# Transformer layer: LoRA embedding, attention, projection and routed low-rank feed-forward

A Trainium2 kernel in raw Bass, and a series of changes to it. Each change is traced through the code, then its result is given.

The kernel runs five phases over 16 tiles of 128 tokens: embedding with a LoRA term, query/key/value products, causal attention over 32 heads, output projection, and a feed-forward with a router over low-rank experts. Float32 operands of the products are split into a high and a low part, the scalar engine (in attention also the vector engine) copying the high part and the vector engine (sometimes gpsimd) subtracting it from the raw value, and `product3` sums three matmuls in PSUM. Each engine runs its own instruction stream, and within a phase counted semaphores order the hand-overs between engines and DMA queues. In `phase_ffn` sync loads the weights in turn into `w_raw[n % WB]` with `WB = 4`; scalar counts its copies on `w_high` and vector its subtractions on `w_split`. Tiles then alternate between two buffers, with tensor, scalar, vector and gpsimd waiting on per-tile counts.

## The inputs

The reference program's inputs, by name, type and shape:

~~~text
x: int32 [1, 2048]
mask_BS_i1_0: int32 [1, 2048]
mask_BS_i0_1: int32 [1, 2048]
L0_tok_weight: float32 [8000, 1024]
L0_tok_lora_A_cl: float32 [8000, 128]
L0_tok_lora_B_cl: float32 [128, 1024]
L0_tok_lora_A_lm: float32 [8000, 128]
L0_tok_lora_B_lm: float32 [128, 1024]
L0_tok_lora_A_cl_prime: float32 [8000, 128]
L0_tok_lora_B_cl_prime: float32 [128, 1024]
L0_attn_w_attn: float32 [1024, 3072]
L0_attn_b_attn: float32 [3072]
L0_attn_w_proj: float32 [1024, 1024]
L0_attn_b_proj: float32 [1024]
L0_ffn_base_W: float32 [1024, 1024]
L0_ffn_base_b: float32 [1024]
L0_ffn_router_W: float32 [15, 1024]
L0_ffn_router_b: float32 [15]
L0_ffn_A: float32 [8, 16, 1024]
L0_ffn_B: float32 [8, 1024, 16]
L0_ffn_expert_map: int32 [15]
~~~

## The kernel

This version passes the check below. Parts that the changes do not touch are left out, as marked.

~~~python
from contextlib import ExitStack
import numpy as np
import concourse.bass as bass
from concourse import mybir
F32 = mybir.dt.float32
F32R = mybir.dt.float32r
I32 = mybir.dt.int32
ALU = mybir.AluOpType
ACT = mybir.ActivationFunctionType
AX_X = mybir.AxisListType.X
P = 128
T = 2048
NT = T // P
D = 1024
KT = D // P
HALF = 512
V = 8000
R = 128
LORA = 3
TOK_SCALE = 2.0
EPS = 1e-5
H = 32
HD = D // H
VC = 2 * HD + 1
QG = 4
NG = NT // QG
ATT_SCALE = 1.0 / HD
CHUNK = 1024
MASKED = -1.0e36
E = 8
ER = 128
NR = 2 * E - 1
ZW = ER + NR + 1
FFN_SCALE = 2.0
WB = 4
# ... lines 36 to 41 left out
def after(eng, sem, value):
    if isinstance(value, int) and value <= 0:
        return
    eng.wait_ge(sem, value)
# ... lines 46 to 68 left out
def product3(pe, out, ah, al, bh, bl, start, stop):
    pe.matmul(out, ah, bh, start=start, stop=False)
    pe.matmul(out, ah, bl, start=False, stop=False)
    return pe.matmul(out, al, bh, start=False, stop=stop)
def wide(t):
    return t.bitcast(F32)
def phase_embed(nc, a, xh, xl, ident, ident_made):
    with ExitStack() as ctx:
        sb = lambda n, s, d=F32: ctx.enter_context(nc.sbuf_tensor(n, s, d))
        ps = lambda n, s: ctx.enter_context(nc.psum_tensor(n, s, F32))
        sem = lambda n: ctx.enter_context(nc.semaphore(n))
# ... lines 80 to 127 left out
        def _(sp):
            sp.dma_start(ids[:], a["ids"]).then_inc(ids_in, 16)
            sp.dma_start(lb_raw[:], a["lora_b"]).then_inc(lb_in, 16)
            def tile(i):
                for b in range(2):
                    t = 2 * i + b
                    after(sp, h_ready, t + 1)
                    sp.dma_start(a["h_dram"][bass.ds(t, 1)].rearrange("a p d -> (a p) d"), w_row[b][:]).then_inc(h_stored[b], 16)
            repeat(sp, NT // 2, tile)
            for b in range(2):
                sp.wait_ge(h_stored[b], 16 * NT // 2)
        @block.gpsimd
        def _(pool):
            passed = nc.alloc_semaphore("passed1")
# ... lines 142 to 163 left out
            def tile(i):
                for b in range(2):
                    t = 2 * i + b
                    if not last_tile(t):
                        gather_a(t + 1, 1 - b, i + b)
                    gather_w(t, b, i)
            repeat(pool, NT // 2, tile, 2)
        @block.vector
        def _(dve):
            passed = nc.alloc_semaphore("passed2")
# ... lines 174 to 232 left out
        def _(act):
            act.wait_ge(lb_in, 16)
            act.activation(lb_h[:], lb_raw[:], ACT.Copy).then_inc(lb_high, 1)
            def high_xt(t, b, col):
                after(act, xt_done, t + 1)
                act.activation(xh[:, :, bass.ds(col, P)], p_xt[b][:], ACT.Copy).then_inc(xt_high, 1)
            def high_at(t, b):
                act.wait_ge(at_done, t + 1)
                after(act, lora_done, 2 * (t - 1))
                act.activation(at_h[b][:], p_at[b], ACT.Copy).then_inc(at_high, 1)
            high_at(0, 0)
            def tile(i):
                for b in range(2):
                    t = 2 * i + b
                    if not last_tile(t):
                        high_at(t + 1, 1 - b)
                    act.wait_ge(var_ready, t + 1)
                    act.activation(sd[:, 1:2], sd[:, 0:1], ACT.Sqrt).then_inc(root_ready, 1)
                    if b == 1:
                        high_xt(t - 1, 0, (t - 1) * P)
                    elif not (isinstance(i, int) and i == 0):
                        high_xt(t - 1, 1, (t - 1) * P)
            repeat(act, NT // 2, tile, 2)
            high_xt(NT - 1, 1, (NT - 1) * P)
# ... lines 257 to 274 left out
            def tile(i):
                for b in range(2):
                    t = 2 * i + b
                    if not last_tile(t):
                        turn_a(t + 1, 1 - b, i + b)
                    pe.wait_ge(at_split, t + 1)
                    for c in range(2):
                        after(pe, h_ready if c else half_ready, t)
                        n = slice(c * HALF, (c + 1) * HALF)
                        for k in range(LORA):
                            last = product3(pe, p_lora[:, n], at_h[b][:, k, :], at_l[b][:, k, :],
                                            lb_h[:, k, n], lb_l[:, k, n], k == 0, k == LORA - 1)
                        last.then_inc(lora_done, 1)
                    if b == 1:
                        turn_x(t - 1, 0)
                    elif not (isinstance(i, int) and i == 0):
                        turn_x(t - 1, 1)
            repeat(pe, NT // 2, tile, 2)
            turn_x(NT - 1, 1)
def phase_qkv(nc, a, xh, xl, ident):
    with ExitStack() as ctx:
        sb = lambda n, s, d=F32: ctx.enter_context(nc.sbuf_tensor(n, s, d))
        ps = lambda n, s: ctx.enter_context(nc.psum_tensor(n, s, F32))
        sem = lambda n: ctx.enter_context(nc.semaphore(n))
        NB = T // HALF
        TB = HALF // P
# ... lines 301 to 329 left out
        block = ctx.enter_context(nc.Block())
        def staggered(eng, n, weights, results):
            weights(0, 0)
            def body(i):
                weights(i, 1)
                if not (isinstance(i, int) and i == 0):
                    results(i - 1, 2)
                results(i, 0)
                weights(i, 2)
                results(i, 1)
                if not (isinstance(i, int) and i == n - 1):
                    weights(i + 1, 0)
            repeat(eng, n, body, 2)
            results(n - 1, 2)
        @block.sync
        def _(sp):
            sp.dma_start(bias[:], a["b_qkv"]).then_inc(bias_in, 16)
            sp.dma_start(rows_raw[:], a["query_rows"]).then_inc(rows_in, 16)
            def store(i, b):
                for k in range(NB):
                    if b < 2:
                        sp.wait_ge(y_split, 2 * NB * i + NB * b + k + 1)
                        to = (bass.ds(i * P, P), slice(k * HALF, (k + 1) * HALF))
                        sp.dma_start(a[("qh", "kh")[b]][to], wide(y_h[k][:])).then_inc(qk_stored[k], 16)
                        sp.dma_start(a[("ql", "kl")[b]][to], wide(y_l[k][:])).then_inc(qk_stored[k], 16)
                    else:
                        sp.wait_ge(v_ready, NB * i + k + 1)
                        sp.dma_start(a["v_dram"][bass.ds(P // HD * i, P // HD), :, TB * k:TB * k + TB, :].rearrange("a p t d -> p a (t d)"),
                                     wide(v_out[k % 2][:]).rearrange("p a t d -> p a (t d)")).then_inc(v_stored[k % 2], 16)
            staggered(sp, KT, lambda i, b: None, store)
            sp.wait_ge(rows_rounded, 1)
            sp.dma_start(a["rows_dram"], wide(rows[:])).then_inc(rows_stored, 16)
            sp.wait_ge(rows_stored, 16)
            for k in range(NB):
                sp.wait_ge(qk_stored[k], 4 * 16 * KT)
            for k in range(2):
                sp.wait_ge(v_stored[k], 2 * 16 * KT)
        @block.gpsimd
        def _(pool):
            passed = nc.alloc_semaphore("passed_wq")
            def load(i, b):
                after_plainly(pool, passed, w_split, 3 * (i - 1) + b + 1)
                pool.dma_start(w_raw[b][:].rearrange("p k c -> p (k c)"),
                               a["w_qkv"][bass.ds(3 * i + b, 1)].rearrange("a p n -> (a p) n")).then_inc(w_in[b], 16)
            staggered(pool, KT, load, lambda i, b: None)
        @block.scalar
        def _(act):
            def weights(i, b):
                act.wait_ge(w_in[b], 16 * i + 16)
                after(act, y_done, NB * (3 * (i - 1) + b + 1))
                act.activation(w_h[b][:], w_raw[b][:], ACT.Copy).then_inc(w_high, 1)
            def results(i, b):
                for k in range(NB):
                    if b < 2:
                        act.wait_ge(y_biased, NB * (3 * i + b) + k + 1)
                        after(act, qk_stored[k], 32 * (2 * i + b))
                        act.activation(y_h[k][:], y[k % 2][:], ACT.Copy).then_inc(y_high, 1)
                    else:
                        act.wait_ge(vt_done, NB * i + k + 1)
                        after(act, v_stored[k % 2], 16 * (2 * i + k // 2))
                        act.activation(v_out[k % 2][:, :, :, 0:HD].rearrange("p a t d -> p t a d"), p_vt[k % 2][:].rearrange(
                            "p t (a d) -> p t a d", a=P // HD), ACT.Copy).then_inc(v_high, 1)
            staggered(act, KT, weights, results)
        @block.vector
        def _(dve):
            for k in range(2):
                dve.memset(wide(v_out[k][:, :, :, 2 * HD:VC]), 1.0).then_inc(v_ones, 1)
            dve.wait_ge(v_ones, 2)
            dve.wait_ge(rows_in, 16)
            dve.tensor_copy(rows[:], rows_raw[:]).then_inc(rows_rounded, 1)
            dve.wait_ge(bias_in, 16)
            def low_v(i, k):
                dve.wait_ge(v_high, NB * i + k + 1)
                dve.tensor_tensor(v_out[k % 2][:, :, :, HD:2 * HD].rearrange("p a t d -> p t a d"),
                                  p_vt[k % 2][:].rearrange("p t (a d) -> p t a d", a=P // HD),
                                  wide(v_out[k % 2][:, :, :, 0:HD].rearrange("p a t d -> p t a d")), ALU.subtract).then_inc(v_ready, 1)
            def weights(i, b):
                dve.wait_ge(w_high, 3 * i + b + 1)
                dve.tensor_tensor(w_l[b][:], w_raw[b][:], wide(w_h[b][:]), ALU.subtract).then_inc(w_split, 1)
            def results(i, b):
                for k in range(NB):
# ... lines 411 to 420 left out
                    if b < 2:
                        dve.wait_ge(y_high, 2 * NB * i + NB * b + k + 1)
                        dve.tensor_tensor(y_l[k][:], y[k % 2][:], wide(y_h[k][:]), ALU.subtract).then_inc(y_split, 1)
                    elif k:
                        low_v(i, k - 1)
# ... lines 426 to 429 left out
        def _(pe):
            def turn_v(i, k):
                pe.wait_ge(y_biased, NB * (3 * i + 2) + k + 1)
                after(pe, v_ready, NB * i + k - 1)
                for t in range(TB):
                    last = pe.transpose(p_vt[k % 2][:, t, :], y[k % 2][:, t * P:(t + 1) * P], ident[:])
                last.then_inc(vt_done, 1)
            def cols(i):
                for b in range(3):
                    g = 3 * i + b
                    pe.wait_ge(w_split, g + 1)
                    for k in range(NB):
                        after(pe, y_biased, NB * (g - 1) + k + 1)
                        n = slice(k * HALF, (k + 1) * HALF)
                        for c in range(KT):
                            last = product3(pe, p_y[k][:], w_h[b][:, c, :], w_l[b][:, c, :], xh[:, c, n], xl[:, c, n],
                                            c == 0, c == KT - 1)
                        last.then_inc(y_done, 1)
                        if b == 0 and not (isinstance(i, int) and i == 0):
                            turn_v(i - 1, k)
            repeat(pe, KT, cols, 2)
            for k in range(NB):
                turn_v(KT - 1, k)
class HeadPlan:
    LAG = 6
    RAW = 8
    RING = 10
    def __init__(self):
# ... lines 458 to 470 left out
        cost = [min(CHUNK, self.width(x) - x[3]) // P for x in scores]
        timed = [(sum(cost[:i]) * (n - 2) // sum(cost), x) for i, x in enumerate(scores)]
        self.last_piece = [max(t for t, x in timed if x[1] == u) for u in range(NG)]
        for u in range(NG):
            timed.append((min(self.last_piece[u] + 3, n - 1) + 0.1, ("shift", u)))
            at = self.ends[u] + self.LAG + 2
            timed.append((at % n + 0.5, ("output", u, at // n)))
        assert max(self.last_piece) <= n - 3
        self.items = [(int(t), x) for t, x in sorted(timed, key=lambda y: y[0])]
        self.high = ["A" if i % 2 else "D" for i in range(n)]
        self.low = ["D" if i in (4, 9, 17, 21, 30) else "P" for i in range(n)]
    def width(self, x):
        return P * (QG * self.groups[x[1]] + x[2] + 1)
    def present(self, h):
        first, last = isinstance(h, int) and h == 0, isinstance(h, int) and h == H - 1
        return [(t, x) for t, x in self.items
                if not (first and x[0] == "output" and x[2]) and not (last and x[0] != "output")]
    def period(self, h):
        late = sum(1 for _, x in self.items if x[0] == "output" and x[2])
        own = [(0, x) for x in self.ahead] if isinstance(h, int) and h == -1 else self.present(h)
# ... lines 491 to 507 left out
def phase_attention(nc, a, o, ident):
    plan = HeadPlan()
    N = len(plan.slots)
    NI = len(plan.items)
    assert NI % 2 == 0 and N % plan.RING == 0 and N % plan.RAW == 0 and N % 2 == 0 and NG % 2 == 0 and len(plan.ahead) % 2 == 0
    BF16 = mybir.dt.bfloat16
    ROWS = 3 * HD
    OC = 80
    MID = HALF // 2
    DELTAS = NT
    with ExitStack() as ctx:
        sb = lambda n, s, d=F32: ctx.enter_context(nc.sbuf_tensor(n, s, d))
        ps = lambda n, s: ctx.enter_context(nc.psum_tensor(n, s, F32))
        sem = lambda n: ctx.enter_context(nc.semaphore(n))
# ... lines 522 to 566 left out
        block = ctx.enter_context(nc.Block())
        def heads(eng, body):
            for h in range(2):
                body(h, h % 3)
            with eng.Fori(0, (H - 5) // 3) as i:
                for b in range(3):
                    body(i * 3 + (2 + b), (2 + b) % 3)
            for h in range(H - 3, H):
                body(h, h % 3)
        def count(kinds, kind, h, s):
            return kinds.count(kind) * h + kinds[:s + 1].count(kind)
        def high_ready(eng, h, s):
            eng_high = {"A": high_a, "D": high_d}[plan.high[s]]
            after(eng, eng_high, count(plan.high, plan.high[s], h, s))
        def low_ready(eng, h, s):
            eng_low = {"P": low_p, "D": low_d}[plan.low[s]]
            after(eng, eng_low, count(plan.low, plan.low[s], h, s))
        def exists(h):
            return not isinstance(h, int) or h >= 0
        def masked_columns(g, k):
            return P * max(0, k - QG * g)
        @block.sync
        def _(sp):
            sp.dma_start(slopes[:], a["slopes"]).then_inc(slopes_in, 16)
            sp.dma_start(key_rows[ROWS:ROWS + 4, :], a["key_rows"]).then_inc(key_rows_in, 16)
            passed = nc.alloc_semaphore("passed_sp")
            def load(h, b):
                row = bass.ds(h * HD, HD)
                for n, (q, k) in enumerate((("qh", "kh"), ("ql", "kh"), ("qh", "kl"))):
                    sp.dma_start(wide(qs[b][n * HD:(n + 1) * HD, :]), a[q][row, :]).then_inc(stack_in[b], 16)
                    sp.dma_start(wide(ks[b][n * HD:(n + 1) * HD, :]), a[k][row, :]).then_inc(stack_in[b], 16)
                sp.dma_start(wide(qs[b][ROWS:ROWS + 4, :]).rearrange("r (g t) -> r g t", g=NG),
                             a["rows_dram"][bass.ds(h * 4, 4), :].unsqueeze(1).to_broadcast([4, NG, HALF])).then_inc(stack_in[b], 48)
                sp.dma_start(wide(vs[b][:]).rearrange("p t d -> p (t d)"),
                             a["v_dram"][bass.ds(h, 1)].rearrange("a p t d -> (a p) (t d)")).then_inc(v_in[b], 48)
            load(0, 0)
            load(1, 1)
            def period(h, b):
                if isinstance(h, int) and h + 2 >= H:
                    return
                after_plainly(sp, passed, st_done, N * h)
                after_plainly(sp, passed, pv_done, N * h)
                load(h + 2, (b + 2) % 3)
            heads(sp, period)
        @block.gpsimd
        def _(pool):
            step = Chain(pool, table_step)
            step.link(pool.iota(pos[:, 0:DELTAS], pattern=[[P, DELTAS]], base=-(DELTAS - QG) * P - MID, channel_multiplier=1,
                                allow_small_or_imprecise_dtypes=True))
            step.link(pool.iota(pos[:, DELTAS:], pattern=[[HALF, NG]], base=MID, channel_multiplier=0,
                                allow_small_or_imprecise_dtypes=True))
            step.link(pool.tensor_copy(ident_b[:], ident[:]))
            step.link(pool.memset(mask_b[:], 0.0))
            step.link(pool.affine_select(out=mask_b[:], in_=mask_b[:], compare_op=ALU.is_ge, fill=MASKED, base=0,
                                         pattern=[[1, P]], channel_multiplier=-1))
            pool.sem_inc(tables_made, 1)
            def period(h, _):
                for s in range(N):
                    if plan.low[s] != "P":
                        continue
                    u, g, k = plan.slots[s]
                    c = masked_columns(g, k)
                    r = s % plan.RING
                    after(pool, exp_done, N * h + s + 1)
                    high_ready(pool, h, s)
                    before = back(h, s, plan.RING, N)
                    after(pool, pv_done, N * before[0] + before[1] + 1)
                    pool.tensor_tensor(pt_l[r][:, c:], pt[s % plan.RAW][:, c:], wide(pt_h[r][:, c:]), ALU.subtract).then_inc(low_p, 1)
            heads(pool, period)
        @block.vector
        def _(dve):
            dve.wait_ge(slopes_in, 16)
            dve.wait_ge(tables_made, 1)
            def tables(h, b):
                after(dve, exp_done, N * (h - 2))
                after(dve, w_made, NG * (h - 2))
                dve.tensor_scalar(spos[b][:], pos[:], slopes[:, bass.ds(h, 1)], None, ALU.mult).then_inc(spos_made, 1)
            def score(x, n, d, buf):
                _, u, q, c = x
# ... lines 646 to 653 left out
            def share_out(h, x, d):
# ... lines 655 to 657 left out
                dve.tensor_tensor(o[:, QG * g:QG * g + QG, bass.ds(h * HD, HD)], osum[:],
                                  share[:].unsqueeze(2).to_broadcast([P, QG, HD]), ALU.mult).then_inc(o_made, 1)
            def item(h, x, n, d, buf):
                if x[0] == "score":
# ... lines 662 to 665 left out
            WIDE = sum(1 for g in plan.groups if g >= NG // 2)
# ... lines 667 to 673 left out
            def w_of(h, b, u, d):
# ... lines 675 to 684 left out
                dve.wait_ge(w_step, steps(h, u + 1))
                dve.tensor_tensor(w_hl[:, u, :, 1], w[:, u, :], wide(w_hl[:, u, :, 0]), ALU.subtract).then_inc(w_made, 1)
            def last_piece(items, u):
                return [d for _, x, _, d in items if x[0] == "score" and x[1] == u][-1]
            def part(h, s):
# ... lines 690 to 695 left out
                if plan.high[s] == "D" or plan.low[s] == "D":
                    dve.wait_ge(exp_done, N * h + s + 1)
                    after(dve, pv_done, N * before[0] + before[1] + 1)
                if plan.high[s] == "D":
                    dve.tensor_copy(pt_h[r][:, c:], pt[s % plan.RAW][:, c:]).then_inc(high_d, 1)
                if plan.low[s] == "D":
                    high_ready(dve, h, s)
                    dve.tensor_tensor(pt_l[r][:, c:], pt[s % plan.RAW][:, c:], wide(pt_h[r][:, c:]), ALU.subtract).then_inc(low_d, 1)
            dve.wait_ge(key_rows_in, 16)
            for b in range(3):
# ... lines 706 to 738 left out
        def _(act):
            def exponentials(h, b, s):
# ... lines 741 to 748 left out
                act.wait_ge(st_done, N * h + s + 1)
                act.activation(pt[s % plan.RAW][:, c:], p_t[s % 2][:, c:], ACT.Exp, bias=spos[b][:, at:at + 1]).then_inc(exp_done, 1)
            def high(h, s):
                if not exists(h) or plan.high[s] != "A":
                    return
# ... lines 754 to 757 left out
                after(act, pv_done, N * before[0] + before[1] + 1)
                act.wait_ge(exp_done, N * h + s + 1)
                act.activation(pt_h[r][:, c:], pt[s % plan.RAW][:, c:], ACT.Copy).then_inc(high_a, 1)
            def copy_out(h, u):
                if not exists(h):
                    return
                act.wait_ge(pv_done, N * h + plan.ends[u] + 1)
                after(act, o_made, NG * h + u - 1)
                act.activation(ot[u % 2][:], p_o[u % 2][0:VC, :], ACT.Copy).then_inc(ot_copied, 1)
            def shift(h, b, x, n, buf):
                g = plan.groups[x[1]]
                act.wait_ge(item_done, n + 1)
                act.activation(qs[b][ROWS:ROWS + 2, g * HALF:(g + 1) * HALF], p_s[buf][0:2, 0:HALF], ACT.Copy).then_inc(shift_used, 1)
            for _, x, n, _ in plan.period(-1):
                if x[0] == "shift":
# ... lines 773 to 791 left out
        def _(pe):
            passed = nc.alloc_semaphore("passed_pe")
# ... lines 794 to 849 left out
            def weigh(h, b, s):
                if not exists(h):
                    return
                u, g, k = plan.slots[s]
                c = masked_columns(g, k)
                r = s % plan.RING
                if s == 0:
                    pe.wait_ge(v_in[b], (h - b) * 16 + 48)
                if k == 0:
                    after(pe, ot_copied, NG * h + u - 1)
                high_ready(pe, h, s)
                pe.matmul(p_o[u % 2][0:VC, c:], vs[b][:, k, :], pt_h[r][:, c:], start=(k == 0), stop=False)
                low_ready(pe, h, s)
                pe.matmul(p_o[u % 2][0:VC, c:], vs[b][:, k, :], pt_l[r][:, c:], start=False, stop=(k == QG * g + QG - 1)
                          ).then_inc(pv_done, 1)
            pe.wait_ge(key_rows_made, 3)
            for i, (_, x, n, _) in enumerate(plan.period(-1)):
                item(-1, 2, i, x, n, n % 2)
            def period(h, b):
                items = plan.period(h)
                for s in range(N):
                    key_scores(h, b, s)
                    for i, (t, x, n, _) in enumerate(items):
# ... lines 873 to 878 left out
            for i, (x, n, d) in enumerate(tail(plan)):
                held = (plan.period(H - 1) + [(0, *y) for y in tail(plan)])[len(plan.period(H - 1)) + i - 2]
                free(held[1], held[3], H - 1)
                turn_out(H - 1, x, plan.buffer(H - 1, len(plan.present(H - 1)) + i)).then_inc(item_done, 1)
def tail(plan):
    _, _, n, d = plan.period(H - 1)[-1]
# ... lines 885 to 893 left out
def phase_project(nc, a, o, norm, ident):
    with ExitStack() as ctx:
        sb = lambda n, s, d=F32: ctx.enter_context(nc.sbuf_tensor(n, s, d))
        ps = lambda n, s: ctx.enter_context(nc.psum_tensor(n, s, F32))
        sem = lambda n: ctx.enter_context(nc.semaphore(n))
# ... lines 899 to 929 left out
        def _(sp):
            sp.dma_start(bias[:], a["b_proj"].to_broadcast([P, D])).then_inc(bias_in, 16)
            for k in range(KT):
                after(sp, w_split, k - WB + 1)
                sp.dma_start(w_raw[k % WB][:], a["w_proj"][k * P:(k + 1) * P, :]).then_inc(w_in[k % WB], 16)
            def tile(i):
                for b in range(2):
                    t = 2 * i + b
                    after(sp, h2_ready, t - 1)
                    sp.dma_start(h_in[b][:], a["h_dram"][bass.ds(t, 1)].rearrange("a p d -> (a p) d")).then_inc(h_loaded[b], 16)
            repeat(sp, NT // 2, tile)
        @block.gpsimd
        def _(pool):
            def copy(t, b):
                after(pool, at_done, t - 1)
                pool.tensor_copy(o_now[b][:], o[:, bass.ds(t, 1), :].rearrange("p a d -> p (a d)")).then_inc(o_copied, 1)
            copy(0, 0)
            pool.wait_ge(bias_in, 16)
            def tile(i):
                for b in range(2):
                    t = 2 * i + b
                    if not (isinstance(i, int) and t == NT - 1):
                        copy(t + 1, 1 - b)
                    pool.wait_ge(h_loaded[b], 16 * i + 16)
                    pool.tensor_tensor(h_in[b][:], h_in[b][:], bias[:], ALU.add).then_inc(h_biased, 1)
            repeat(pool, NT // 2, tile)
        @block.scalar
        def _(act):
            def high(t, b):
                act.wait_ge(at_done, t + 1)
                after(act, e_done, t - 1)
                act.activation(a_h[b][:], p_x[:], ACT.Copy).then_inc(at_high, 1)
            for k in range(KT):
                act.wait_ge(w_in[k % WB], 16 * (k // WB + 1))
                act.activation(w_h[:, k, :], w_raw[k % WB][:], ACT.Copy).then_inc(w_high, 1)
                if k == 0:
                    high(0, 0)
            def tile(i):
                for b in range(2):
                    t = 2 * i + b
                    if not (isinstance(i, int) and t == NT - 1):
                        high(t + 1, 1 - b)
                    act.wait_ge(var_ready, t + 1)
                    act.activation(sd[:, 1:2], sd[:, 0:1], ACT.Sqrt).then_inc(root_ready, 1)
            repeat(act, NT // 2, tile)
        @block.vector
        def _(dve):
            passed = nc.alloc_semaphore("passed6")
            ln = Chain(dve, ln_step, passed)
            def low(t, b):
                dve.wait_ge(at_high, t + 1)
                dve.tensor_tensor(a_l[b][:], p_x[:], wide(a_h[b][:]), ALU.subtract).then_inc(at_split, 1)
            for k in range(KT):
                dve.wait_ge(w_high, k + 1)
                dve.tensor_tensor(w_l[:, k, :], w_raw[k % WB][:], wide(w_h[:, k, :]), ALU.subtract).then_inc(w_split, 1)
                if k == 0:
                    low(0, 0)
            def tile(i):
                ln.begin(i)
                for b in range(2):
                    t = 2 * i + b
                    if not (isinstance(i, int) and t == NT - 1):
                        low(t + 1, 1 - b)
                    dve.wait_ge(h_biased, t + 1)
                    dve.wait_ge(e_done, t + 1)
                    dve.wait_ge(o_copied, t + 1)
                    dve.tensor_tensor(o[:, bass.ds(t, 1), :].rearrange("p a d -> p (a d)"), p_e[b][:], h_in[b][:], ALU.add
                                      ).then_inc(h2_ready, 1)
                    after_plainly(dve, passed, h2_ready, t + 1)
                    for k in range(2):
                        ins = dve.bn_stats(stats[:, k, :], o[:, bass.ds(t, 1), k * HALF:(k + 1) * HALF].rearrange("p a d -> p (a d)"))
                    ln.link(ins, plainly=True)
                    ln.link(dve.bn_aggr(mv[:], stats[:]))
                    dve.tensor_copy(norm[:, bass.ds(t, 1), 0:1].rearrange("p a k -> p (a k)"), mv[:, 0:1])
                    dve.tensor_scalar(sd[:, 0:1], mv[:, 1:2], EPS, None, ALU.add).then_inc(var_ready, 1)
                    root_of_variance(dve, ln, root_ready, t + 1, sd, norm[:, bass.ds(t, 1), 1:2].rearrange("p a k -> p (a k)")
                                     ).then_inc(norm_ready, 1)
            repeat(dve, NT // 2, tile)
        @block.tensor
        def _(pe):
            def turn(t, b):
                pe.wait_ge(o_copied, t + 1)
                after(pe, at_split, t)
                for k in range(KT):
                    last = pe.transpose(p_x[:, k, :], o_now[b][:, k * P:(k + 1) * P], ident[:])
                last.then_inc(at_done, 1)
            turn(0, 0)
            def tile(i):
                for b in range(2):
                    t = 2 * i + b
                    pe.wait_ge(at_split, t + 1)
                    after(pe, h2_ready, t - 1)
                    for c in range(2):
                        n = slice(c * HALF, (c + 1) * HALF)
                        for k in range(KT):
                            if isinstance(t, int) and t == 0 and c == 0:
                                pe.wait_ge(w_split, k + 1)
                            last = product3(pe, p_e[b][:, n], a_h[b][:, k, :], a_l[b][:, k, :], w_h[:, k, n], w_l[:, k, n],
                                            k == 0, k == KT - 1)
                        if c == 0 and not (isinstance(i, int) and t == NT - 1):
                            turn(t + 1, 1 - b)
                    last.then_inc(e_done, 1)
            repeat(pe, NT // 2, tile)
def phase_ffn(nc, a, o, norm, ident):
    with ExitStack() as ctx:
        sb = lambda n, s, d=F32: ctx.enter_context(nc.sbuf_tensor(n, s, d))
        ps = lambda n, s: ctx.enter_context(nc.psum_tensor(n, s, F32))
        sem = lambda n: ctx.enter_context(nc.semaphore(n))
        RAW = KT * ZW
# ... lines 1039 to 1068 left out
        hw = sb("hw", [P, ER])
        hwt_h = sb("hwt_h", [P, P], F32R)
        hwt_l = sb("hwt_l", [P, P], F32R)
        p_x = ps("p_x3", [P, KT, P])
        p_e = [ps(f"p_f{b}", [P, D]) for b in range(2)]
        p_z = ps("p_z", [P, HALF])
        p_hw = ps("p_hw", [P, HALF])
        small_in = sem("small_in")
        bias_in = sem("f_bias_in")
        w_in = [sem(f"wf_in{k}") for k in range(WB)]
        w_high = sem("wf_high")
        w_split = sem("wf_split")
        map_step = sem("map_step")
        norm_got = sem("norm_got")
        rest_ready = sem("rest_ready")
        xn_ready = sem("xn3_ready")
        xt_done = sem("xt3_done")
        xt_high = sem("xt3_high")
        xt_split = sem("xt3_split")
# ... lines 1088 to 1098 left out
        block = ctx.enter_context(nc.Block())
        def last_tile(i, t):
            return isinstance(i, int) and t == NT - 1
        @block.sync
        def _(sp):
            sp.dma_start(r_bias[:], a["b_router"].to_broadcast([P, NR])).then_inc(small_in, 16)
            sp.dma_start(emap[:], a["expert_map"].to_broadcast([P, NR])).then_inc(small_in, 16)
            sp.dma_start(bias[:], a["b_base"].to_broadcast([P, D])).then_inc(bias_in, 16)
            for n, (src, w, _, _) in enumerate(weights):
                after(sp, w_split, n - WB + 1)
                sp.dma_start(w_raw[n % WB][:, 0:w], src).then_inc(w_in[n % WB], 16)
            def tile(i):
                for b in range(2):
                    t = 2 * i + b
                    sp.wait_ge(out_ready, t + 1)
                    sp.dma_start(a["out"][bass.ds(t, 1)].rearrange("a p d -> (a p) d"), out[b][:]).then_inc(stored[b], 16)
            repeat(sp, NT // 2, tile)
            for b in range(2):
                sp.wait_ge(stored[b], 16 * NT // 2)
        @block.gpsimd
        def _(pool):
            pool.wait_ge(bias_in, 16)
            def tile(i):
                for b in range(2):
                    t = 2 * i + b
                    after(pool, xn_ready, t - 1)
                    pool.tensor_copy(norm_now[b][:], norm[:, bass.ds(t, 1), :].rearrange("p a k -> p (a k)")).then_inc(norm_got, 1)
                    after(pool, out_ready, t - 1)
                    pool.tensor_tensor(rest[b][:], o[:, bass.ds(t, 1), :].rearrange("p a d -> p (a d)"), bias[:], ALU.add
                                       ).then_inc(rest_ready, 1)
            repeat(pool, NT // 2, tile)
        @block.scalar
        def _(act):
            def high(t, b):
                act.wait_ge(xt_done, t + 1)
                after(act, e_done, t - 1)
                act.activation(x_h[b][:], p_x[:], ACT.Copy).then_inc(xt_high, 1)
            for n, (_, w, wh, _) in enumerate(weights):
                act.wait_ge(w_in[n % WB], 16 * (n // WB + 1))
                act.activation(wh, w_raw[n % WB][:, 0:w], ACT.Copy).then_inc(w_high, 1)
                if n == 0:
                    high(0, 0)
            def tile(i):
                for b in range(2):
                    t = 2 * i + b
                    act.wait_ge(logit_ready, t + 1)
                    act.activation(ex[:], logit[:], ACT.Exp, bias=peak[:, 1:2], accum_out=ex_sum[:, 0:1]).then_inc(exp_ready, 1)
                    if not last_tile(i, t):
                        high(t + 1, 1 - b)
                    act.wait_ge(hwt_done, t + 1)
                    after(act, e_done, t)
                    act.activation(hwt_h[:], p_hw[:, 0:P], ACT.Copy).then_inc(hwt_high, 1)
            repeat(act, NT // 2, tile)
        @block.vector
        def _(dve):
            passed = nc.alloc_semaphore("passed7")
# ... lines 1155 to 1160 left out
            def normalise(t, b):
                dve.wait_ge(norm_got, t + 1)
                after(dve, xt_done, t)
                dve.tensor_scalar(xn[:], o[:, bass.ds(t, 1), :].rearrange("p a d -> p (a d)"), norm_now[b][:, 0:1],
                                  norm_now[b][:, 1:2], ALU.subtract, ALU.mult).then_inc(xn_ready, 1)
            def low(t, b):
                dve.wait_ge(xt_high, t + 1)
                dve.tensor_tensor(x_l[b][:], p_x[:], wide(x_h[b][:]), ALU.subtract).then_inc(xt_split, 1)
            normalise(0, 0)
            for n, (_, w, wh, wl) in enumerate(weights):
                dve.wait_ge(w_high, n + 1)
                dve.tensor_tensor(wl, w_raw[n % WB][:, 0:w], wide(wh), ALU.subtract).then_inc(w_split, 1)
                if n == 0:
                    low(0, 0)
            r = Chain(dve, route, passed)
            def tile(i):
                r.begin(i)
                for b in range(2):
                    t = 2 * i + b
                    if not last_tile(i, t):
                        normalise(t + 1, 1 - b)
                    dve.wait_ge(z_done, t + 1)
                    r.link(dve.tensor_tensor(logit[:], p_z[:, ER:ER + NR], r_bias[:], ALU.add))
                    r.link(dve.tensor_reduce(peak[:, 0:1], logit[:], AX_X, ALU.max))
                    dve.tensor_scalar(peak[:, 1:2], peak[:, 0:1], -1.0, None, ALU.mult).then_inc(logit_ready, 1)
                    dve.wait_ge(exp_ready, t + 1)
                    r.link(dve.reciprocal(ex_sum[:, 1:2], ex_sum[:, 0:1]))
                    r.link(dve.tensor_scalar(prob[:], ex[:], ex_sum[:, 1:2], None, ALU.mult), plainly=True)
                    r.link(dve.max(top8[:], prob[:]), plainly=True)
                    r.link(dve.match_replace(unchosen[:], top8[:], prob[:], 0.0))
                    r.link(dve.tensor_tensor(prob[:], prob[:], unchosen[:], ALU.subtract))
                    r.link(dve.tensor_tensor(spread[:], onehot[:], prob[:].unsqueeze(1).to_broadcast([P, E, NR]), ALU.mult))
                    r.link(dve.tensor_reduce(gate[:], spread[:], AX_X, ALU.add))
                    after(dve, hwt_done, t)
                    dve.tensor_tensor(hw[:].rearrange("p (e r) -> p e r", e=E), p_z[:, 0:ER].rearrange("p (e r) -> p e r", e=E),
                                      gate[:].unsqueeze(2).to_broadcast([P, E, ER // E]), ALU.mult).then_inc(hw_ready, 1)
                    if not last_tile(i, t):
                        low(t + 1, 1 - b)
                    dve.wait_ge(hwt_high, t + 1)
                    dve.tensor_tensor(hwt_l[:], p_hw[:, 0:P], wide(hwt_h[:]), ALU.subtract).then_inc(hwt_split, 1)
                    dve.wait_ge(e_done, t + 1)
                    dve.wait_ge(rest_ready, t + 1)
                    after(dve, stored[b], 16 * i)
                    dve.tensor_tensor(out[b][:], p_e[b][:], rest[b][:], ALU.add).then_inc(out_ready, 1)
            repeat(dve, NT // 2, tile)
        @block.tensor
        def _(pe):
            def turn(t):
                pe.wait_ge(xn_ready, t + 1)
                after(pe, xt_split, t)
                for k in range(KT):
                    last = pe.transpose(p_x[:, k, :], xn[:, k * P:(k + 1) * P], ident[:])
                last.then_inc(xt_done, 1)
            turn(0)
            def base(t, b, c):
                n = slice(c * HALF, (c + 1) * HALF)
                for k in range(KT):
                    if isinstance(t, int) and t == 0 and c == 0:
                        pe.wait_ge(w_split, k + 2)
                    product3(pe, p_e[b][:, n], x_h[b][:, k, :], x_l[b][:, k, :], w_h[:, k, n], w_l[:, k, n], k == 0, False)
            def tile(i):
                for b in range(2):
                    t = 2 * i + b
                    pe.wait_ge(xt_split, t + 1)
                    if isinstance(t, int) and t == 0:
                        pe.wait_ge(w_split, 1)
                    after(pe, hw_ready, t)
                    for k in range(KT):
                        last = product3(pe, p_z[:, 0:ZW], x_h[b][:, k, :], x_l[b][:, k, :], z_h[:, k, :], z_l[:, k, :],
                                        k == 0, k == KT - 1)
                    last.then_inc(z_done, 1)
                    after(pe, out_ready, t - 1)
                    base(t, b, 0)
                    if not last_tile(i, t):
                        turn(t + 1)
                    pe.wait_ge(hw_ready, t + 1)
                    after(pe, hwt_split, t)
                    pe.transpose(p_hw[:, 0:P], hw[:], ident[:]).then_inc(hwt_done, 1)
                    base(t, b, 1)
                    pe.wait_ge(hwt_split, t + 1)
                    if isinstance(t, int) and t == 0:
                        pe.wait_ge(w_split, len(weights))
                    for c in range(2):
                        n = slice(c * HALF, (c + 1) * HALF)
                        last = product3(pe, p_e[b][:, n], hwt_h[:], hwt_l[:], l_h[:, n], l_l[:, n], False, True)
                    last.then_inc(e_done, 1)
            repeat(pe, NT // 2, tile)
def build(nc, a):
    with ExitStack() as ctx:
        ident = ctx.enter_context(nc.sbuf_tensor("ident", [P, P], F32))
        norm = ctx.enter_context(nc.sbuf_tensor("norm", [P, NT, 2], F32))
        ident_made = ctx.enter_context(nc.semaphore("ident_made"))
        with ExitStack() as front:
            xh = front.enter_context(nc.sbuf_tensor("xh", [P, KT, T], F32R))
            xl = front.enter_context(nc.sbuf_tensor("xl", [P, KT, T], F32R))
            phase_embed(nc, a, xh, xl, ident, ident_made)
            phase_qkv(nc, a, xh, xl, ident)
        o = ctx.enter_context(nc.sbuf_tensor("o", [P, NT, D], F32))
# ... lines 1259 to 1261 left out
def kernel(x, mask_BS_i1_0, mask_BS_i0_1, L0_tok_weight, L0_tok_lora_A_cl, L0_tok_lora_B_cl, L0_tok_lora_A_lm,
# ... lines 1263 to 1295 left out
    for name, v in ins.items():
        v = np.ascontiguousarray(v)
        arrays["in_" + name] = v
        a[name] = nc.dram_tensor("in_" + name, v.shape, mybir.dt.from_np(v.dtype), kind="ExternalInput").ap()
    for name in ("qh", "ql", "kh", "kl"):
        a[name] = nc.dram_tensor(name + "_scratch", (D, T), F32, kind="Internal").ap()
    a["v_dram"] = nc.dram_tensor("v_scratch", (H, P, NT, VC), F32, kind="Internal").ap()
    a["rows_dram"] = nc.dram_tensor("rows_scratch", (4 * H, HALF), F32, kind="Internal").ap()
    a["h_dram"] = nc.dram_tensor("h_scratch", (NT, P, D), F32, kind="Internal").ap()
    a["out"] = nc.dram_tensor("out_dram", (NT, P, D), F32, kind="ExternalOutput").ap()
# ... lines 1306 to 1309 left out
~~~

## The check

Each version is built for the chip and then run in the instruction-level simulator with its race detector on. The run must end, and the outputs must be finite and agree with the reference within bounds. A version can fail by a data race (a PSUM bank conflict among them), a semaphore race, a deadlock, NaN or inf, wrong values, a read of memory that it has not written, or a refusal by the build. The simulator fills memory that was never written with NaN and refuses most reads of bytes that still belong to an earlier tile.

## Change 1, to the kernel above

This one passes the check and is taken as given; a later change starts from it.

~~~diff
--- before.py
+++ after.py
@@ -477,8 +477,9 @@
             timed.append((at % n + 0.5, ("output", u, at // n)))
         assert max(self.last_piece) <= n - 3
         self.items = [(int(t), x) for t, x in sorted(timed, key=lambda y: y[0])]
-        self.high = ["A" if i % 2 else "D" for i in range(n)]
-        self.low = ["D" if i in (4, 9, 17, 21, 30) else "P" for i in range(n)]
+        full = ()
+        self.high = ["F" if i in full else "A" if i % 2 else "D" for i in range(n)]
+        self.low = ["F" if i in full else "D" if i in (4, 9, 17, 21, 30) else "P" for i in range(n)]
     def width(self, x):
         return P * (QG * self.groups[x[1]] + x[2] + 1)
     def present(self, h):
@@ -576,9 +577,13 @@
         def count(kinds, kind, h, s):
             return kinds.count(kind) * h + kinds[:s + 1].count(kind)
         def high_ready(eng, h, s):
+            if plan.high[s] == "F":
+                return after(eng, exp_done, N * h + s + 1)
             eng_high = {"A": high_a, "D": high_d}[plan.high[s]]
             after(eng, eng_high, count(plan.high, plan.high[s], h, s))
         def low_ready(eng, h, s):
+            if plan.low[s] == "F":
+                return after(eng, pv_done, N * h + s + 1)
             eng_low = {"P": low_p, "D": low_d}[plan.low[s]]
             after(eng, eng_low, count(plan.low, plan.low[s], h, s))
         def exists(h):
@@ -858,9 +863,14 @@
                 if k == 0:
                     after(pe, ot_copied, NG * h + u - 1)
                 high_ready(pe, h, s)
+                last_key = k == QG * g + QG - 1
+                if plan.high[s] == "F":
+                    pe.matmul(p_o[u % 2][0:VC, c:], wide(vs[b][:, k, :]), pt[s % plan.RAW][:, c:], start=(k == 0), stop=last_key
+                              ).then_inc(pv_done, 1)
+                    return
                 pe.matmul(p_o[u % 2][0:VC, c:], vs[b][:, k, :], pt_h[r][:, c:], start=(k == 0), stop=False)
                 low_ready(pe, h, s)
-                pe.matmul(p_o[u % 2][0:VC, c:], vs[b][:, k, :], pt_l[r][:, c:], start=False, stop=(k == QG * g + QG - 1)
+                pe.matmul(p_o[u % 2][0:VC, c:], vs[b][:, k, :], pt_l[r][:, c:], start=False, stop=last_key
                           ).then_inc(pv_done, 1)
             pe.wait_ge(key_rows_made, 3)
             for i, (_, x, n, _) in enumerate(plan.period(-1)):
~~~

## Change 2, on top of change 1

~~~diff
--- before.py
+++ after.py
@@ -1179,9 +1179,8 @@
             normalise(0, 0)
             for n, (_, w, wh, wl) in enumerate(weights):
                 dve.wait_ge(w_high, n + 1)
-                dve.tensor_tensor(wl, w_raw[n % WB][:, 0:w], wide(wh), ALU.subtract).then_inc(w_split, 1)
-                if n == 0:
-                    low(0, 0)
+                dve.tensor_tensor(wl, w_raw[n % 2][:, 0:w], wide(wh), ALU.subtract).then_inc(w_split, 1)
+            low(0, 0)
             r = Chain(dve, route, passed)
             def tile(i):
                 r.begin(i)
@@ -1222,34 +1221,29 @@
                     last = pe.transpose(p_x[:, k, :], xn[:, k * P:(k + 1) * P], ident[:])
                 last.then_inc(xt_done, 1)
             turn(0)
-            def base(t, b, c):
+            pe.wait_ge(w_split, len(weights))
+            def base(b, c):
                 n = slice(c * HALF, (c + 1) * HALF)
                 for k in range(KT):
-                    if isinstance(t, int) and t == 0 and c == 0:
-                        pe.wait_ge(w_split, k + 2)
                     product3(pe, p_e[b][:, n], x_h[b][:, k, :], x_l[b][:, k, :], w_h[:, k, n], w_l[:, k, n], k == 0, False)
             def tile(i):
                 for b in range(2):
                     t = 2 * i + b
                     pe.wait_ge(xt_split, t + 1)
-                    if isinstance(t, int) and t == 0:
-                        pe.wait_ge(w_split, 1)
                     after(pe, hw_ready, t)
                     for k in range(KT):
                         last = product3(pe, p_z[:, 0:ZW], x_h[b][:, k, :], x_l[b][:, k, :], z_h[:, k, :], z_l[:, k, :],
                                         k == 0, k == KT - 1)
                     last.then_inc(z_done, 1)
                     after(pe, out_ready, t - 1)
-                    base(t, b, 0)
+                    base(b, 0)
                     if not last_tile(i, t):
                         turn(t + 1)
                     pe.wait_ge(hw_ready, t + 1)
                     after(pe, hwt_split, t)
                     pe.transpose(p_hw[:, 0:P], hw[:], ident[:]).then_inc(hwt_done, 1)
-                    base(t, b, 1)
+                    base(b, 1)
                     pe.wait_ge(hwt_split, t + 1)
-                    if isinstance(t, int) and t == 0:
-                        pe.wait_ge(w_split, len(weights))
                     for c in range(2):
                         n = slice(c * HALF, (c + 1) * HALF)
                         last = product3(pe, p_e[b][:, n], hwt_h[:], hwt_l[:], l_h[:, n], l_l[:, n], False, True)
~~~

The change makes the vector engine's weight subtraction index `w_raw` by `n % 2`, moves `low(0, 0)` behind that loop, and replaces the tensor engine's staged `w_split` waits by one wait after `turn(0)`. Two things are to be checked: whether each subtraction reads the `w_raw` buffer that holds weight `n`, and whether `w_split` can reach `len(weights)` without tensor work queued behind that wait.

Sync puts weight `n` into `w_raw[n % WB]` with `WB = 4`, so weight 2 lies in `w_raw[2]` and weight 4 goes into `w_raw[0]`. At `n = 2` the subtraction now reads `w_raw[0]`. Sync may start weight 4 at `w_split` 1, which the subtraction of weight 0 gives. The read at `n = 2` waits only for `w_high` at 3; behind that stand scalar's waits for 16 on `w_in[0]`, `w_in[1]` and `w_in[2]`, that is for weights 0, 1 and 2. Weight 4 raises `w_in[0]` to 32, and no wait of the vector engine up to that read covers that value. Its DMA write and the read of `w_raw[0]` are unordered.

The increments of `w_split` need scalar to pass `high(0, 0)`, which waits for `xt_done` at 1. `turn(0)` gives that ahead of the new wait, so no circle forms there.

A second fault is that `w_raw[0]` minus the high part of weight 2 is no low part of weight 2. Outputs are compared after the run; the data race is met during it.

Verdict: it fails with a data race.

Result: the version failed with a data race.

~~~text
RaceCondition: Single-core race (core 0)
READ(wf_raw0) without proper synchronization with prior op WRITE(wf_raw0) that updates wf_in0 to 32, but this READ only waited on wf_in0 >= 16. The prior op is SDMA packets on HWDGE queue of SP (qSPDynamicHW) engines 0,1,2,3,4,5,6,7,8,9,10,11,12,13,14,15 (#471 on engine 0).
Prior Instruction I-14131 :  SP DMACopy wait:S[wf_split]>=1 out=[dt.float32@wf_raw0_set:[[1152, 128], [1, 1024]]] in=[dt.float32@in_w_base_set+393216:[[1024, 128], [1, 1024]]] queue=qSPDynamicHW mode=Copy oob_is_err=True cce_op=AluOpType.bypass single_packet=False ant_dge_precooked=True  update:S[wf_in0]+=16
[cut]
~~~

## Change 3, to the kernel above

~~~diff
--- before.py
+++ after.py
@@ -1212,34 +1212,29 @@
                     last = pe.transpose(p_x[:, k, :], xn[:, k * P:(k + 1) * P], ident[:])
                 last.then_inc(xt_done, 1)
             turn(0)
-            def base(t, b, c):
+            pe.wait_ge(w_split, len(weights))
+            def base(b, c):
                 n = slice(c * HALF, (c + 1) * HALF)
                 for k in range(KT):
-                    if isinstance(t, int) and t == 0 and c == 0:
-                        pe.wait_ge(w_split, k + 2)
                     product3(pe, p_e[b][:, n], x_h[b][:, k, :], x_l[b][:, k, :], w_h[:, k, n], w_l[:, k, n], k == 0, False)
             def tile(i):
                 for b in range(2):
                     t = 2 * i + b
                     pe.wait_ge(xt_split, t + 1)
-                    if isinstance(t, int) and t == 0:
-                        pe.wait_ge(w_split, 1)
                     after(pe, hw_ready, t)
                     for k in range(KT):
                         last = product3(pe, p_z[:, 0:ZW], x_h[b][:, k, :], x_l[b][:, k, :], z_h[:, k, :], z_l[:, k, :],
                                         k == 0, k == KT - 1)
                     last.then_inc(z_done, 1)
                     after(pe, out_ready, t - 1)
-                    base(t, b, 0)
+                    base(b, 0)
                     if not last_tile(i, t):
                         turn(t + 1)
                     pe.wait_ge(hw_ready, t + 1)
                     after(pe, hwt_split, t)
                     pe.transpose(p_hw[:, 0:P], hw[:], ident[:]).then_inc(hwt_done, 1)
-                    base(t, b, 1)
+                    base(b, 1)
                     pe.wait_ge(hwt_split, t + 1)
-                    if isinstance(t, int) and t == 0:
-                        pe.wait_ge(w_split, len(weights))
                     for c in range(2):
                         n = slice(c * HALF, (c + 1) * HALF)
                         last = product3(pe, p_e[b][:, n], hwt_h[:], hwt_l[:], l_h[:, n], l_l[:, n], False, True)
~~~

The change replaces the tensor engine's staged first-tile waits on `w_split` by one wait for `len(weights)` after `turn(0)`, and drops the parameter `t` from `base`. Two things are to be checked: whether all increments of `w_split` can happen without tensor work queued behind that wait, and whether the one wait covers every read of the split weights in `tile` and `base`.

Vector increments `w_split` once per weight, after `dve.wait_ge(w_high, n + 1)`. Scalar's copies wait for `w_in`, and sync's loads for `w_split` at `n - WB + 1`. The only tensor results inside these loops are needed after `n == 0`: `low(0, 0)` waits for `xt_high` at 1, and `high(0, 0)` for `xt_done` at 1. `turn(0)` supplies the latter and stands before the new wait. Its own needs are `xn_ready` at 1, from `normalise(0, 0)` ahead of vector's loop, and `after(pe, xt_split, 0)`, which returns at once. All `len(weights)` increments can therefore happen while tensor waits.

The removed counts were 1 for `z_h` and `z_l`, `k + 2` (2 to 9) for `w_h[:, k, n]` and `w_l[:, k, n]`, and `len(weights)` for `l_h` and `l_l`. The new count reaches its value only when every subtraction is complete, and each had waited for its high copy, so both halves are written. The wait precedes `repeat(pe, NT // 2, tile)`'s work in tensor's stream, that is every `product3`. `base` used `t` for nothing but the removed wait.

Verdict: it passes the check.

Result: the version passed the check.

## Change 4, to the kernel above

~~~diff
--- before.py
+++ after.py
@@ -1075,7 +1075,7 @@
         p_hw = ps("p_hw", [P, HALF])
         small_in = sem("small_in")
         bias_in = sem("f_bias_in")
-        w_in = [sem(f"wf_in{k}") for k in range(WB)]
+        w_in = [sem(f"wf_in{k}") for k in range(2)]
         w_high = sem("wf_high")
         w_split = sem("wf_split")
         map_step = sem("map_step")
@@ -1105,8 +1105,8 @@
             sp.dma_start(emap[:], a["expert_map"].to_broadcast([P, NR])).then_inc(small_in, 16)
             sp.dma_start(bias[:], a["b_base"].to_broadcast([P, D])).then_inc(bias_in, 16)
             for n, (src, w, _, _) in enumerate(weights):
-                after(sp, w_split, n - WB + 1)
-                sp.dma_start(w_raw[n % WB][:, 0:w], src).then_inc(w_in[n % WB], 16)
+                after(sp, w_split, n - 1)
+                sp.dma_start(w_raw[n % 2][:, 0:w], src).then_inc(w_in[n % 2], 16)
             def tile(i):
                 for b in range(2):
                     t = 2 * i + b
@@ -1134,10 +1134,9 @@
                 after(act, e_done, t - 1)
                 act.activation(x_h[b][:], p_x[:], ACT.Copy).then_inc(xt_high, 1)
             for n, (_, w, wh, _) in enumerate(weights):
-                act.wait_ge(w_in[n % WB], 16 * (n // WB + 1))
-                act.activation(wh, w_raw[n % WB][:, 0:w], ACT.Copy).then_inc(w_high, 1)
-                if n == 0:
-                    high(0, 0)
+                act.wait_ge(w_in[n % 2], 16 * (n // 2 + 1))
+                act.activation(wh, w_raw[n % 2][:, 0:w], ACT.Copy).then_inc(w_high, 1)
+            high(0, 0)
             def tile(i):
                 for b in range(2):
                     t = 2 * i + b
@@ -1169,9 +1168,8 @@
             normalise(0, 0)
             for n, (_, w, wh, wl) in enumerate(weights):
                 dve.wait_ge(w_high, n + 1)
-                dve.tensor_tensor(wl, w_raw[n % WB][:, 0:w], wide(wh), ALU.subtract).then_inc(w_split, 1)
-                if n == 0:
-                    low(0, 0)
+                dve.tensor_tensor(wl, w_raw[n % 2][:, 0:w], wide(wh), ALU.subtract).then_inc(w_split, 1)
+            low(0, 0)
             r = Chain(dve, route, passed)
             def tile(i):
                 r.begin(i)
~~~

The change stages the weights of `phase_ffn` through two buffers of `w_raw` and two `w_in` semaphores instead of `WB`, and moves `high(0, 0)` and `low(0, 0)` behind the weight loops. Two things are to be checked: whether sync refills `w_raw[n % 2]` only after scalar and vector have finished with weight `n - 2`, and whether the moved calls leave no cycle with the tensor engine's waits.

For `n` of 2 and more, sync waits for `w_split` at `n - 1` before it writes `w_raw[n % 2]`. Vector subtracts in order, so increment `n - 1` belongs to weight `n - 2`, the buffer's last content. That subtraction had waited for `w_high` at `n - 1`, which scalar gives with its copy of weight `n - 2`. Both readers are finished before the refill.

Weight `n` is load number `n // 2 + 1` on `w_in[n % 2]`, matching `16 * (n // 2 + 1)`. The Trainium skill's page "DMA: Bandwidth & Descriptors" warns of two DMAs in flight on one semaphore. Here load `n - 2` has been waited for by scalar before load `n` starts, so each count has one meaning.

The weight loops now wait only on `w_in`, `w_high` and `w_split`, which sync, scalar and vector supply among themselves. They end without tensor. `high(0, 0)` then needs `xt_done` at 1 from `turn(0)`, whose `xn_ready` comes from `normalise(0, 0)` before vector's loop. `low(0, 0)` follows and raises `xt_split` to 1, for which tensor's first tile waits. No circle exists.

Verdict: it passes the check.

Result: the version passed the check.
